# A change to a kernel

A Trainium2 kernel in raw Bass. Each change is traced through the code before it is run; then its result is given, and at the end why.

## The inputs

From the reference program:

~~~python
kernel_name = 'mk_decoder_preln_d2_seqx_r8_a3b781'
~~~

The reference program's inputs, by name, type and shape:

~~~text
x: float32 [8, 128, 256]
ctx_512: float32 [8, 128, 64]
L0_attn_W_attn: float32 [256, 768]
L0_attn_b_attn: float32 [768]
L0_attn_W_proj: float32 [256, 256]
L0_attn_b_proj: float32 [256]
L0_ffn_router_weight: float32 [256, 64]
L0_ffn_gate_proj: float32 [64, 256, 96]
L0_ffn_up_proj: float32 [64, 256, 96]
L0_ffn_down_proj: float32 [64, 96, 256]
L1_attn_Wq: float32 [256, 256]
L1_attn_bq: float32 [256]
L1_attn_Wk: float32 [64, 256]
L1_attn_bk: float32 [64]
L1_attn_Wv: float32 [64, 256]
L1_attn_bv: float32 [64]
L1_attn_Wo: float32 [256, 256]
L1_attn_bo: float32 [256]
L1_xattn_Wq: float32 [2048, 256]
L1_xattn_w_kc_q: float32 [16, 128, 192]
L1_xattn_w_kc_kv: float32 [16, 128, 64]
L1_xattn_W_qr: float32 [16, 192, 64]
L1_xattn_W_kr: float32 [16, 64, 64]
L1_xattn_Wo: float32 [256, 2048]
L1_ffn_gate_weight: float32 [16, 256]
L1_ffn_w_gate: float32 [16, 256, 176]
L1_ffn_w_up: float32 [16, 256, 176]
L1_ffn_w_down: float32 [16, 176, 256]
L1_ffn_ws_gate: float32 [256, 352]
L1_ffn_ws_up: float32 [256, 352]
L1_ffn_ws_down: float32 [352, 256]
~~~

## The kernel

This version passes the check below. Parts that the changes do not touch are left out, as marked.

~~~python
from contextlib import ExitStack
import concourse.bass as bass
from concourse import mybir
F32 = mybir.dt.float32
F32R = mybir.dt.float32r
BF16 = mybir.dt.bfloat16
I32 = mybir.dt.int32
U32 = mybir.dt.uint32
ALU = mybir.AluOpType
ACT = mybir.ActivationFunctionType
AX = mybir.AxisListType
B, S, D = 8, 128, 256
C = 64
KC = D // 128
PAIRS = B // 2
EPS = 1e-5
E0, I0, TOP0, CAP = 64, 96, 8, 128
NSLOT = E0 * CAP
NTOK = B * S
HX, KX, QX, RX = 16, 128, 192, 64
HQ = QX // 2
E1, I1, TOP1 = 16, 176, 4
NF, FH = E1 + 2, I1 // 2
RING = 4
class Chain:
    def __init__(self, eng, sem):
        self.eng, self.sem, self.n = eng, sem, 0
    def turn(self):
        self.eng.sem_clear(self.sem)
        self.n = 0
    def __call__(self, ins):
        self.n += 1
        ins.then_inc(self.sem, 1)
        self.eng.wait_ge(self.sem, self.n)
class Attention:
    def __init__(self, name, strips, dim, shared, causal, biased, scale):
        self.name, self.strips, self.dim, self.shared = name, strips, dim, shared
        self.causal, self.biased, self.scale = causal, biased, scale
        self.width = 128 // strips
        self.heads = 8 * strips
        self.jobs = [(half, row) for half in range(2) for row in range(strips)]
        self.kgroups = 2 if shared else 8
        self.kbanks = -(-self.kgroups // 4)
        self.banks = self.kbanks + 2
        self.bias = 3 * dim
        self.top = self.bias + (2 if biased else 0)
        self.rows = self.top + 2
    def head(self, half, row, g):
        return (self.strips * half + row) * 4 + g if self.shared else 4 * (4 * half + g) + row
L0 = Attention("a0", 4, 8, False, True, True, 8.0 ** -0.5)
X0 = Attention("x0", 4, 8, True, False, True, 8.0 ** -0.5)
L1 = Attention("a1", 2, 16, True, True, False, 16.0 ** -0.5)
XJ = HX // 4
class Phase:
    def __init__(self, sem, base, per):
        self.sem, self.base, self.per = sem, base, per
    def after(self):
        return {n: self.base.get(n, 0) + PAIRS * k for n, k in self.per.items()}
    def wait(self, eng, name, p, k):
        eng.wait_ge(self.sem[name], p * self.per[name] + (self.base.get(name, 0) + k))
PER_A = dict(stats=3, rstd=3, xn=2, xnt_ps=2, xnt_sb=2, qkv_ps=1, qkv_sb=2, kq_ps=L0.banks + X0.banks,
             kq_sb=L0.banks + X0.banks, s_ps=16, s_max=16, top=4, q2_ps=4, q2_sb=4, st_ps=16, st_exp=16, pv_ps=16,
             on_sb=1, ot_ps=1, ot_sb=1, pr_ps=1)
PER_B = dict(stats=3, rstd=3, xn=3, xnt_ps=3, xnt_sb=3, qkv_ps=1, qkv_sb=1, kq_ps=L1.banks, kq_sb=L1.banks,
             s_ps=4 + XJ, s_max=4 + XJ, top=2, q2_ps=2, q2_sb=2, st_ps=4 + XJ, st_exp=4 + XJ, pv_ps=4 + XJ,
             on_sb=1, ot_ps=1, ot_sb=1, pr_ps=2, kv_sb=1, kt_ps=1, kt_sb=1, qb_ps=XJ, rope=2 * XJ, rsum=2 * XJ, qk_ps=XJ, qk_sb=XJ,
             nm_ps=1, nm_sb=1, cn_sb=XJ, ct_ps=2, ct_sb=2)
OFF = {L0: dict(kq=0, s=0, q2=0), X0: dict(kq=L0.banks, s=8, q2=2), L1: dict(kq=0, s=0, q2=0)}
def attention_steps(a):
    half = len(a.jobs) // 2
    return ([("kq", a, n) for n in range(a.banks)]
            + [("s", a, n) for n in range(half)] + [("q2", a, 0)]
            + [("s", a, n) for n in range(half, 2 * half)] + [("q2", a, 1)]
            + [("st", a, n) for n in range(2 * half + 1)])
A_HEAD = [("prenorm",)]
A_STEPS = [("turn", 0), ("qkv", L0), *attention_steps(L0), ("out", 0), ("proj", 0), ("norm", X0),
           *attention_steps(X0), ("xout",), ("rnorm",), ("turn", 1), ("logits",), ("choose",), ("place",), ("weigh",),
           ("prenorm",), *[("scatter", j) for j in range(TOP0)]]
B_HEAD = [("gather", j) for j in range(TOP0)]
QUERIES = [step for n in range(XJ + 1) for step in
           ([("keys", n - 1)] if n >= 1 else []) + ([("big", n, 0), ("big", n, 1)] if n < XJ else [])]
B_STEPS = [("sum",), ("norm", L1), ("turn", 0), ("qkv", L1), *attention_steps(L1), ("out", 0), ("proj", 0),
           ("xnorm",), ("turn", 1), *QUERIES, *[("xs", n) for n in range(XJ)],
           ("xmax",), *[("xst", n) for n in range(XJ + 1)], ("xct", 0), ("xct", 1), ("xproj",), ("rnorm",), ("turn", 2),
           ("logits",), ("choose",)]
B_STEPS[-16:-8] = [x for pair in zip(B_STEPS[-16:-8], B_HEAD) for x in pair]
LENGTH = dict(turn=1.5, qkv=7, kq=1.2, s=1.4, q2=1.8, st=2.2, out=2.5, proj=3, norm=4, xout=2, rnorm=2.5, logits=1.5,
              choose=2, place=1, weigh=4, prenorm=1.5, scatter=0.1, gather=0.1, sum=6, xnorm=3, big=2.2, keys=2.5, xs=2,
              xmax=1.5, xst=2.8, xct=1.5, xproj=3.5)
LAG_A, LAG_B = 0.3, 0.3
def spans(steps):
    ends, t = [], 0.0
    for step in steps:
        t += LENGTH[step[0]]
        ends.append(t)
    return [(e - LENGTH[x[0]] / 2) / t for e, x in zip(ends, steps)], [e / t for e in ends]
def merged(a, b):
    marks = [(m, 0, x) for m, x in zip(spans(a)[0], a)] + [(m, 1, x) for m, x in zip(spans(b)[0], b)]
    return [(which, x) for _, which, x in sorted(marks, key=lambda m: m[:2])]
def two_streams(eng, head, steps, lag, do, turn=lambda: None):
    ends = spans(steps)[1]
    lead, tail = (sum(e <= at for e in ends) for at in (lag, 1 - lag))
    def both(a, pa, b, pb):
        for which, step in merged(a, b):
            do(*((0, pa) if which == 0 else (1, pb)), *step)
    turn()
    for u in range(2):
        for step in head:
            do(u, -1, *step)
    for step in steps[:lead]:
        do(0, 0, *step)
    with eng.Fori(0, PAIRS - 1) as p:
        turn()
        both(steps[lead:], p, steps[:tail], p)
        both(steps[:lead], p + 1, steps[tail:], p)
    turn()
    both(steps[lead:], PAIRS - 1, steps[:tail], PAIRS - 1)
    for step in steps[tail:]:
        do(1, PAIRS - 1, *step)
def next_batch(p):
    return None if isinstance(p, int) and p == PAIRS - 1 else p + 1
class Sems(dict):
    def __init__(self, nc, ctx, stage, names):
        self.make = lambda n: ctx.enter_context(nc.semaphore(f"{stage}_{n}"))
        self.names = names.split()
    def __missing__(self, n):
        assert n in self.names, n
        self[n] = self.make(n)
        return self[n]
sems = Sems
ROUTE_SEMS = "lg_ps top ex msk pos_ps idx xn_st scat done"
MOE_SEMS = ("credit xg0 xg1 xg2 xg3 wl0 wl1 wl2 wl3 xt_ps xt_sb h_ps sg a_sb y_ps y_sb yst0 yst1 yst2 yst3 slots")
FFN_SEMS = "free wl0 wl1 g_ps sg a_sb y_ps y_sb x_new"
def program(nc, t, out, stages):
    with ExitStack() as ctx:
        def sb(name, shape, dt=F32):
            return ctx.enter_context(nc.sbuf_tensor(name, shape, dt))
        bank = [ctx.enter_context(nc.psum_tensor(f"bank{n}", [128, 512], F32)) for n in range(8)]
        PA, PB, PC, PD = ([bank[4 * u + n] for u in range(2)] for n in range(4))
        x = sb("x", [128, B, D])
        ctxt = sb("ctxt", [128, B, C])
        ident = sb("ident", [128, 128])
        identb = sb("identb", [128, 128], BF16)
        maskq = sb("maskq", [128, 128], BF16)
        maskk = sb("maskk", [128, 128], BF16)
        alibi = sb("alibi", [128, 1])
        neghalf = sb("neghalf", [128, 1])
        eps = sb("eps", [128, 1])
        area0 = sb("area0", [128, KC * 3 * D + 3 * D])
        w_qkv0 = area0[:, 0:KC * 3 * D].rearrange("p (c n) -> p c n", c=KC)
        b_qkv0 = area0[:, KC * 3 * D:]
        w_pr0 = sb("w_pr0", [128, KC, D])
        b_pr0 = sb("b_pr0", [128, D])
        def two(name, shape, dt=F32):
            return [sb(f"{name}{u}", shape, dt) for u in range(2)]
        never = sb("never", [128, 128])
        neverT = sb("neverT", [128, 128])
        stats, mv, var, rstd = two("stats", [128, 6]), two("mv", [128, 2]), two("var", [128, 1]), two("rstd", [128, 1])
        xn, xnT = two("xn", [128, D]), two("xnT", [128, KC, 128])
        nmx, nmr = two("nmx", [128, 32]), two("nmr", [128, 32], F32R)
        qarea = two("qarea", [128, 8 * 128])
# ... lines 162 to 170 left out
        PT = two("PT", [128, 2, 4, 128])
# ... lines 172 to 185 left out
        ex = sb("ex", [128, E0])
        msk = sb("msk", [128, E0])
# ... lines 188 to 195 left out
        w8 = sb("w8", [128, B, 8])
# ... lines 197 to 209 left out
        yg = two("yg", [128, 8, D])
        w8c = sb("w8c", [128, 8])
# ... lines 212 to 231 left out
        def qkT(u, n):
            tile = qarea[u][0:C, :].rearrange("p (h t) -> p h t", h=8) if n < 2 else qk2[u][:]
            return tile[:, 4 * (n % 2):4 * (n % 2) + 4, :]
# ... lines 235 to 247 left out
        xn3 = nc.dram_tensor("xn3", [NTOK + 1, D], F32).ap()
        table = nc.dram_tensor("table", [NSLOT, 1], I32).ap()
        yrows = nc.dram_tensor("yrows", [NSLOT + 1, D], F32).ap()
        loaded = sems(nc, ctx, "load", "x ctx const w0 w1 fill")
        chains = sems(nc, ctx, "chain", "dve pool act")
        ready = sems(nc, ctx, "ready", "pads masks")
        stream = [sems(nc, ctx, f"s{u}", " ".join({**PER_A, **PER_B})) for u in range(2)]
        SA = [Phase(stream[u], {}, PER_A) for u in range(2)]
        SB = [Phase(stream[u], SA[u].after(), PER_B) for u in range(2)]
        fold = sems(nc, ctx, "fold", "ld0 ld1 ps sb free")
        r0 = sems(nc, ctx, "r0", ROUTE_SEMS)
        m0 = sems(nc, ctx, "m0", MOE_SEMS)
        c0 = sems(nc, ctx, "c0", "credit0 credit1 yg0 yg1")
        r1 = sems(nc, ctx, "r1", ROUTE_SEMS)
        f1 = sems(nc, ctx, "f1", FFN_SEMS)
        stored = ctx.enter_context(nc.semaphore("stored"))
# ... lines 264 to 266 left out
        N_W0, N_W1 = 5, len(consts1) + 5
        def at(tile, u, p):
            return tile[:, bass.ds(p * 2 + u, 1), :].rearrange("p a d -> p (a d)")
        def xb(b):
            return x[:, bass.ds(b, 1), :].rearrange("p a d -> p (a d)")
        block = ctx.enter_context(nc.Block())
        @block.sync
        def _(sp):
# ... lines 275 to 294 left out
            with sp.Fori(0, HX // 4) as hp:
                for v in range(2):
                    sp.wait_ge(fold["free"], hp * 2 + v + 1)
                    for dst, src in ((fq, "wq_x"), (fc, "w_kc_q"), (fr, "w_qr"), (fk, "w_kr"), (fv, "w_kc_kv"), (fo, "wo_x")):
                        sp.dma_start(dst[v], t[src][bass.ds(hp * 2 + v, 1)].rearrange("a p u n -> p (a u) n")) \
                            .then_inc(fold[f"ld{v}"], 16)
            def store_rows(u, p):
                SA[u].wait(sp, "xn", p, 2)
                sp.dma_start(xn3[0:NTOK, :].rearrange("(b p) d -> b p d", p=128)[bass.ds(p * 2 + u, 1)]
                             .rearrange("a p d -> (a p) d"), xn[u][:]).then_inc(r0["xn_st"], 16)
            with sp.Fori(0, PAIRS) as p:
                store_rows(0, p)
                store_rows(1, p)
            sp.wait_ge(r0["scat"], 16 * 8 * B)
            sp.wait_ge(loaded["fill"], 16 * 3)
            sp.dma_start(slots[:], table.rearrange("(p e) a -> p (e a)", e=E0)).then_inc(m0["slots"], 16)
            yv = yrows[0:NSLOT, :].rearrange("(p e) d -> e p d", e=E0)
            def load_expert(u, e):
                sp.dma_start(wgu[:, u, :, :], t["w_gu0"][bass.ds(e, 1)].rearrange("a (c p) n -> p (a c) n", p=128)) \
                    .then_inc(m0[f"wl{u}"], 16)
                sp.dma_start(wdn[:, u, :], t["L0_ffn_down_proj"][bass.ds(e, 1)].rearrange("a p d -> p (a d)")) \
                    .then_inc(m0[f"wl{u}"], 16)
            def store_expert(u, e):
                sp.wait_ge(m0["y_sb"], e + 1)
                sp.dma_start(yv[bass.ds(e, 1)].rearrange("a p d -> (a p) d"), ye[:, u, :]).then_inc(m0[f"yst{u}"], 16)
# ... lines 320 to 327 left out
            def load_ffn(u, e):
                sp.dma_start(wf[:, u], t["w_gu1"][bass.ds(e, 1)].rearrange("a (c p) n -> p (a c) n", p=128)) \
                    .then_inc(f1[f"wl{u}"], 16)
                sp.dma_start(wfd[:, u], t["w_d1"][bass.ds(e, 1)].rearrange("a (c p) n -> p (a c) n", p=FH)) \
                    .then_inc(f1[f"wl{u}"], 16)
# ... lines 333 to 345 left out
        def _(pool):
            chain = Chain(pool, chains["pool"])
            def norm_rstd(s, u, p, k):
                s[u].wait(pool, "stats", p, k)
                chain(pool.tensor_tensor(var[u][:], mv[u][:, 1:2], eps[:], ALU.add))
                pool.tensor_tensor(rstd[u][:], var[u][:], neghalf[:], ALU.pow).then_inc(stream[u]["rstd"], 1)
# ... lines 352 to 354 left out
            pool.wait_ge(loaded["w1"], 16 * N_W1)
            def step_a(u, p, what, a=None, n=None):
                if what == "prenorm":
                    if next_batch(p) is not None:
                        norm_rstd(SA, u, next_batch(p), 1)
                elif what == "norm":
                    norm_rstd(SA, u, p, 2)
                elif what == "rnorm":
                    norm_rstd(SA, u, p, 3)
                elif what == "scatter":
                    if a == 0:
                        pool.wait_ge(r0["idx"], p * 2 + u + 1)
                        if not (isinstance(p, int) and p == 0 and u == 0):
                            pool.wait_ge(r0["scat"], (p * 2 + u) * (16 * TOP0))
                        chain(pool.tensor_copy(idxw[:], at(idx8, u, p)))
                        chain(pool.tensor_copy(tokw[:], tokall[:, bass.ds(p * 2 + u, 1)]))
                    pool.indirect_dma_start(table[:, :], bass.IndirectOffsetOnAxis(idxw[:, a:a + 1], 0), tokw[:, :],
                                            None, bounds_check=NSLOT - 1, oob_is_err=False) \
                        .then_inc(r0["scat"], 16)
            two_streams(pool, A_HEAD, A_STEPS, LAG_A, step_a, chain.turn)
            pool.sem_inc(m0["credit"], RING)
            pool.wait_ge(m0["slots"], 16)
            pool.wait_ge(r0["xn_st"], 16 * B)
            with pool.Fori(0, E0 // RING) as i:
                chain.turn()
                for u in range(RING):
                    pool.wait_ge(m0["credit"], i * RING + u + 1)
                    chain(pool.tensor_copy(ixe[:, u, :], slots[:, bass.ds(i * RING + u, 1)]))
                    pool.indirect_dma_start(xe[:, u, :], None, xn3[:, :],
                                            bass.IndirectOffsetOnAxis(ixe[:, u, :], 0)).then_inc(m0[f"xg{u}"], 16)
            for u in range(RING):
                pool.wait_ge(m0[f"yst{u}"], 16 * (E0 // RING + 1))
            for u in range(2):
                pool.sem_inc(c0[f"credit{u}"], 1)
            def step_b(u, p, what, a=None, n=None):
                if what == "gather":
                    q = next_batch(p)
                    if q is None:
                        return
                    if a == 0:
                        pool.wait_ge(c0[f"credit{u}"], q + 1)
                        if not (isinstance(q, int) and q == 0 and u == 0):
                            pool.wait_ge(c0[f"yg{1 - u}"], (q + u) * (16 * TOP0))
                        chain(pool.tensor_copy(idxw[:], at(idx8, u, q)))
                    pool.indirect_dma_start(yg[u][:, a, :], None, yrows[:, :],
                                            bass.IndirectOffsetOnAxis(idxw[:, a:a + 1], 0)) \
                        .then_inc(c0[f"yg{u}"], 16)
                elif what == "norm":
                    norm_rstd(SB, u, p, 1)
                elif what == "xnorm":
                    norm_rstd(SB, u, p, 2)
                elif what == "rnorm":
                    norm_rstd(SB, u, p, 3)
                elif what == "keys":
                    for k in range(2):
                        SB[u].wait(pool, "rope", p, 2 * a + k + 1)
                        pool.tensor_tensor(rp[u][:, 2 * k], rp[u][:, 2 * k], rp[u][:, 2 * k + 1], ALU.add) \
                            .then_inc(stream[u]["rsum"], 1)
            two_streams(pool, B_HEAD, B_STEPS, LAG_B, step_b, chain.turn)
        @block.scalar
        def _(act):
            def copy(dst, src):
                return act.activation(dst, src, ACT.Copy)
            def turned(s, u, p, k):
                s[u].wait(act, "xnt_ps", p, k)
                copy(xnT[u][:], PD[u][:, 0:D].rearrange("p (c t) -> p c t", c=KC)).then_inc(stream[u]["xnt_sb"], 1)
            def attention(s, u, p, what, a, n):
                off, sg_ = OFF[a], stream[u]
                if what == "kq":
                    s[u].wait(act, "kq_ps", p, off["kq"] + n + 1)
                    g = min(4, a.kgroups) if n < a.kbanks else 4
                    dst = kT[u][:, 4 * n:4 * n + g, :] if n < a.kbanks else qT[u][:, 4 * (n - a.kbanks):4 * (n - a.kbanks) + 4, :]
                    copy(dst, (PC, PD)[n % 2][u][:, 0:128 * g].rearrange("p (g t) -> p g t", g=g)).then_inc(sg_["kq_sb"], 1)
                elif what == "q2":
                    s[u].wait(act, "q2_ps", p, off["q2"] + n + 1)
                    copy(qT[u][:, 4 * n:4 * n + 4, :], PD[u][:].rearrange("p (g t) -> p g t", g=4)).then_inc(sg_["q2_sb"], 1)
                elif what == "st" and n < len(a.jobs):
                    s[u].wait(act, "st_ps", p, off["s"] + n + 1)
                    if n >= 2:
# ... lines 434 to 436 left out
            def out_turned(s, u, p):
                s[u].wait(act, "ot_ps", p, 1)
                copy(onT[u][:], PD[u][:, 0:D].rearrange("p (c t) -> p c t", c=KC)).then_inc(stream[u]["ot_sb"], 1)
            chain = Chain(act, chains["act"])
            with act.Fori(0, HX // 2) as hp:
                for u in range(2):
# ... lines 443 to 447 left out
                    copy(weff[64 * u:64 * u + 64, bass.ds(hp, 1), :].rearrange("p a d -> p (a d)"),
                         bank[3 * u + 2][64 * u:64 * u + 64, 0:D]).then_inc(fold["sb"], 1)
            def step_a(u, p, what, a=None, n=None):
                if what == "turn":
                    turned(SA, u, p, a + 1)
                elif what in ("kq", "q2", "st"):
                    attention(SA, u, p, what, a, n)
                elif what == "out":
                    out_turned(SA, u, p)
                elif what == "choose":
                    act.wait_ge(r0["top"], p * 2 + u + 1)
                    act.activation(ex[:], lg[:], ACT.Exp, bias=nmax[:]).then_inc(r0["ex"], 1)
            two_streams(act, A_HEAD, A_STEPS, LAG_A, step_a)
            def turned_expert(e, u):
                act.wait_ge(m0["xt_ps"], e + 1)
                copy(xeT[:, u % 2], bank[6 + u % 2][:, 0:D].rearrange("p (c t) -> p c t", c=KC)).then_inc(m0["xt_sb"], 1)
            def gate_expert(e, u):
                act.wait_ge(m0["h_ps"], e + 1)
                act.activation(sg[:, u % 2, :], bank[u % 2][0:I0, 0:128], ACT.Silu).then_inc(m0["sg"], 1)
# ... lines 467 to 471 left out
            for u in range(RING):
                if u < RING - 1:
                    turned_expert(E0 - RING + u + 1, u + 1)
                gate_expert(E0 - RING + u, u)
            def step_b(u, p, what, a=None, n=None):
                sg_, s = stream[u], SB[u]
                if what == "turn":
                    if a == 2:
                        s.wait(act, "xnt_ps", p, 3)
                        copy(xT6[:, :, bass.ds(p * 2 + u, 1), :].rearrange("p c a t -> p c (a t)"),
                             PD[u][:, 0:D].rearrange("p (c t) -> p c t", c=KC))
                    turned(SB, u, p, a + 1)
                    if a == 1:
                        s.wait(act, "kt_ps", p, 1)
                        copy(kvT[u][:], PC[u][0:C, 0:128]).then_inc(sg_["kt_sb"], 1)
                elif what in ("kq", "q2", "st"):
                    attention(SB, u, p, what, a, n)
                elif what == "out":
                    out_turned(SB, u, p)
                elif what == "keys":
                    n = a
                    s.wait(act, "qk_ps", p, n + 1)
                    copy(qkT(u, n), (PC, PD)[n % 2][u][0:C, :].rearrange("p (h t) -> p h t", h=4)) \
                        .then_inc(sg_["qk_sb"], 1)
                elif what == "xmax":
                    s.wait(act, "nm_ps", p, 1)
                    copy(nmT[u][:], PD[u][0:HX, 0:128]).then_inc(sg_["nm_sb"], 1)
                elif what == "xst" and a < XJ:
                    n = a
                    s.wait(act, "st_ps", p, 4 + n + 1)
                    if n >= 2:
                        s.wait(act, "pv_ps", p, 4 + n - 1)
                    act.activation(PT[u][:, n % 2], (PA, PB)[n % 2][u][:].rearrange("p (g t) -> p g t", g=4), ACT.Exp) \
                        .then_inc(sg_["st_exp"], 1)
                elif what == "xct":
                    n = a
                    s.wait(act, "ct_ps", p, n + 1)
                    copy(cT[u][:, 4 * n:4 * n + 4, :], (PC, PD)[n][u][:].rearrange("p (h t) -> p h t", h=4)) \
                        .then_inc(sg_["ct_sb"], 1)
                elif what == "choose":
                    act.wait_ge(r1["top"], p * 2 + u + 1)
                    act.activation(ex[:, 0:E1], lgp[:, 0:E1], ACT.Exp, bias=nmax[:]).then_inc(r1["ex"], 1)
            two_streams(act, B_HEAD, B_STEPS, LAG_B, step_b)
            with act.Fori(0, NF // 2) as i:
                for u in range(2):
                    for th in range(2):
                        for f in range(2):
                            act.wait_ge(f1["g_ps"], i * 8 + u * 4 + th * 2 + f + 1)
                            act.wait_ge(f1["free"], i * 8 + u * 4 + th * 2 + f + 1)
                            act.activation(sgf[:, f, :], bank[2 * f][0:FH, :], ACT.Silu).then_inc(f1["sg"], 1)
        @block.tensor
        def _(pe):
            def norm_turn(s, u, p, k):
                s[u].wait(pe, "xn", p, k)
                for c in range(KC):
                    last = pe.transpose(PD[u][:, 128 * c:128 * c + 128], xn[u][:, 128 * c:128 * c + 128], ident[:])
                last.then_inc(stream[u]["xnt_ps"], 1)
            def rows_times(dst, lhs, w, lo, n):
                for c in range(KC):
                    last = pe.matmul(dst, lhs[:, c, :], w[:, c, lo:lo + n], start=(c == 0), stop=(c == KC - 1))
                return last
            def attention(s, u, p, what, a, n, queries, keys, values):
# ... lines 534 to 537 left out
                if what == "kq":
                    if n == 0:
                        s.wait(pe, "qkv_sb", p, 2 if a is X0 else 1)
                    if n >= 2:
                        s.wait(pe, "kq_sb", p, off["kq"] + n - 1)
# ... lines 543 to 563 left out
                elif what == "q2":
                    s.wait(pe, "top", p, off["q2"] + n + 1)
                    if n == 1:
                        s.wait(pe, "q2_sb", p, off["q2"] + 1)
# ... lines 568 to 606 left out
            def out_turn(s, u, p):
                s[u].wait(pe, "on_sb", p, 1)
                for c in range(KC):
                    last = pe.transpose(PD[u][:, 128 * c:128 * c + 128], on[u][:, 128 * c:128 * c + 128], ident[:])
                last.then_inc(stream[u]["ot_ps"], 1)
            def project(s, u, p, w):
                s[u].wait(pe, "ot_sb", p, 1)
                rows_times(PA[u][:, 0:D], onT[u], w, 0, D).then_inc(stream[u]["pr_ps"], 1)
# ... lines 615 to 617 left out
            pe.wait_ge(loaded["w1"], 16 * N_W1)
            pe.sem_inc(fold["free"], 2)
            def fold_pair(hp, v, turn):
                pe.wait_ge(fold[f"ld{v}"], turn * 96 + 96)
                for u in range(2):
                    if not (isinstance(hp, int) and hp == 0):
                        pe.wait_ge(fold["sb"], hp * 2 + u - 1)
                    for c in range(KC):
                        pe.matmul(bank[3 * u][:, QX * c:QX * c + QX], fq[v][:, u, 128 * c:128 * c + 128], fc[v][:, u, :],
                                  start=True, stop=True)
                    for half in range(2):
                        pe.matmul(bank[3 * u + 1][0:HQ, C * half:C * half + C], fr[v][:, u, HQ * half:HQ * half + HQ],
                                  fk[v][:, u, :], start=True, stop=True)
                    last = pe.matmul(bank[3 * u + 2][64 * u:64 * u + 64, 0:D], fv[v][:, u, :], fo[v][:, u, :],
                                     start=True, stop=True)
                    last.then_inc(fold["ps"], 1)
                pe.wait_ge(fold["ps"], hp * 2 + 2)
                pe.sem_inc(fold["free"], 1)
            for v in range(2):
                fold_pair(v, v, 0)
            with pe.Fori(1, HX // 4) as i:
                for v in range(2):
                    fold_pair(i * 2 + v, v, i)
            pe.wait_ge(fold["sb"], HX)
            def step_a(u, p, what, a=None, n=None):
                if what == "turn":
                    norm_turn(SA, u, p, a + 1)
                elif what == "qkv":
                    SA[u].wait(pe, "xnt_sb", p, 1)
                    rows_times(PA[u][:], xnT[u], w_qkv0, 0, 2 * D)
                    rows_times(PB[u][:, 0:D], xnT[u], w_qkv0, 2 * D, D).then_inc(stream[u]["qkv_ps"], 1)
                elif what in ("kq", "s", "q2", "st"):
                    attention(SA, u, p, what, a, n, qpad[u], kpad[u] if a is L0 else kpadx[u][:],
                              vx[u] if a is L0 else vc[u])
                elif what == "out":
                    out_turn(SA, u, p)
                elif what == "proj":
                    project(SA, u, p, w_pr0)
                elif what == "logits":
                    SA[u].wait(pe, "xnt_sb", p, 2)
                    rows_times(PA[u][:, 0:E0], xnT[u], w_rt0, 0, E0).then_inc(r0["lg_ps"], 1)
                elif what == "place":
                    pe.wait_ge(r0["msk"], p * 2 + u + 1)
                    pe.matmul(PB[u][:, 0:E0], tri[:], msk[:], start=True, stop=False)
                    pe.matmul(PB[u][:, 0:E0], ones[:], macc[:], start=False, stop=True).then_inc(r0["pos_ps"], 1)
            two_streams(pe, A_HEAD, A_STEPS, LAG_A, step_a)
            def turn_expert(e, u, i):
                v = u % 2
                pe.wait_ge(m0[f"xg{u % RING}"], (i + u // RING) * 16 + 16)
                if not (isinstance(e, int) and e < 2):
                    pe.wait_ge(m0["xt_sb"], e - 1)
                for c in range(KC):
                    last = pe.transpose(bank[6 + v][:, 128 * c:128 * c + 128], xe[:, u % RING, 128 * c:128 * c + 128], ident[:])
                last.then_inc(m0["xt_ps"], 1)
            def inner(e, u, i):
                v = u % 2
                pe.wait_ge(m0["xt_sb"], e + 1)
                pe.sem_inc(m0["credit"], 1)
                pe.wait_ge(m0[f"wl{u}"], i * 32 + 32)
                for k in range(2):
                    for c in range(KC):
                        last = pe.matmul(bank[v][0:I0, 128 * k:128 * k + 128], wgu[:, u, c, I0 * k:I0 * k + I0],
                                         xeT[:, v, c, :], start=(c == 0), stop=(c == KC - 1))
                last.then_inc(m0["h_ps"], 1)
            def outer(e, u):
                pe.wait_ge(m0["a_sb"], e + 1)
                if not (isinstance(e, int) and e < 2):
                    pe.wait_ge(m0["y_sb"], e - 1)
                pe.matmul(bank[2 + u % 2][:, 0:D], aT[:, u % 2, :], wdn[:, u % RING, :], start=True, stop=True) \
                    .then_inc(m0["y_ps"], 1)
            def experts(i):
                for u in range(RING):
                    first, last = isinstance(i, int) and i == 0, isinstance(i, int) and i == E0 // RING - 1
                    e = i * RING + u
                    if not (last and u == RING - 1):
                        turn_expert(e + 1, u + 1, i)
                    inner(e, u, i)
                    if not (first and u == 0):
                        outer(e - 1, (u - 1) % RING)
# ... lines 697 to 701 left out
            outer(E0 - 1, RING - 1)
            def step_b(u, p, what, a=None, n=None):
                s, sg_ = SB[u], stream[u]
                if what == "turn":
# ... lines 706 to 742 left out
                elif what == "xs":
# ... lines 744 to 747 left out
                    elif n == 0:
                        s.wait(pe, "rope", p, 2 * XJ)
                    for h in range(4):
                        last = pe.matmul((PA, PB)[n % 2][u][:, 128 * h:128 * h + 128], qkT(u, n)[:, h, :], kvT[u][:],
                                         start=True, stop=True)
                    last.then_inc(sg_["s_ps"], 1)
                elif what == "xmax":
                    s.wait(pe, "s_max", p, 4 + XJ)
                    pe.transpose(PD[u][0:HX, 0:128], nmx[u][:, 0:HX], ident[:]).then_inc(sg_["nm_ps"], 1)
                elif what == "xst":
# ... lines 758 to 779 left out
                elif what == "xct":
                    n = a
                    s.wait(pe, "cn_sb", p, XJ)
                    for h in range(4):
                        last = pe.transpose((PC, PD)[n][u][:, 128 * h:128 * h + 128],
# ... lines 785 to 791 left out
                elif what == "logits":
                    s.wait(pe, "xnt_sb", p, 3)
                    rows_times(PB[u][:, 0:E1], xnT[u], w_rt1, 0, E1).then_inc(r1["lg_ps"], 1)
            two_streams(pe, B_HEAD, B_STEPS, LAG_B, step_b)
            pe.wait_ge(r1["done"], B)
            def ffn_inner(step, u, th, f):
                if not (isinstance(step, int) and step == 0):
                    pe.wait_ge(f1["a_sb"], step * 2 + f - 1)
                for k in range(2):
                    for c in range(KC):
                        last = pe.matmul(bank[2 * f + k][0:FH, :], wf[:, u, c, I1 * k + FH * f:I1 * k + FH * f + FH],
                                         xT6[:, c, 4 * th:4 * th + 4, :].rearrange("p b t -> p (b t)"),
                                         start=(c == 0), stop=(c == KC - 1))
                last.then_inc(f1["g_ps"], 1)
            def ffn_outer(step, u, th, quarters):
                pe.wait_ge(f1["a_sb"], step * 2 + 2)
                for q in quarters:
                    if not (isinstance(step, int) and step == 0):
                        pe.wait_ge(f1["y_sb"], step * 4 + q - 3)
                    for f in range(2):
                        last = pe.matmul(bank[4 + q][:, 0:D], af[th][:, f, 128 * q:128 * q + 128], wfd[:, u, f, :],
                                         start=(f == 0), stop=(f == 1))
                    last.then_inc(f1["y_ps"], 1)
            def ffn_turn(i):
                for u in range(2):
                    pe.wait_ge(f1[f"wl{u}"], i * 32 + 32)
                    for th in range(2):
                        step = i * 4 + u * 2 + th
                        for f in range(2):
                            ffn_inner(step, u, th, f)
                            if not (isinstance(i, int) and step == 0):
                                ffn_outer(step - 1, u if th else 1 - u, 1 - th, (2 * f, 2 * f + 1))
# ... lines 824 to 828 left out
        def _(dve):
            chain = Chain(dve, chains["dve"])
            def norm(s, u, p, k):
                chain(dve.bn_stats(stats[u][:], at(x, u, p)))
                dve.bn_aggr(mv[u][:], stats[u][:]).then_inc(stream[u]["stats"], 1)
                s[u].wait(dve, "rstd", p, k)
                return (at(x, u, p), mv[u][:, 0:1], rstd[u][:], ALU.subtract, ALU.mult)
            def split(dst, src, dim, heads, highs, low, last_sem=None):
                step = highs[1] - highs[0]
                for at_ in highs:
                    high = dve.tensor_copy(dst[:, :, at_:at_ + dim].bitcast(F32R), src)
                chain(high)
                return dve.tensor_tensor(dst[:, :, low:low + dim], src, dst[:, :, highs[0]:highs[0] + dim], ALU.subtract)
            def maxima(s, u, p, a, n):
# ... lines 843 to 850 left out
                if row == w - 1:
# ... lines 852 to 855 left out
                    dve.tensor_tensor(q[:, :, a.top + 1], m, q[:, :, a.top], ALU.subtract) \
                        .then_inc(stream[u]["top"], 1)
            def weighted(s, u, p, a, dst):
                w = a.dim + 1
                pv = PC[u][:, 0:w * a.heads].rearrange("p (h w) -> p h w", w=w)
                s[u].wait(dve, "pv_ps", p, OFF[a]["s"] + len(a.jobs))
                chain(dve.reciprocal(rden[u][:, 0:a.heads], pv[:, :, a.dim]))
                return dve.tensor_tensor(dst.rearrange("p (h d) -> p h d", d=a.dim), pv[:, :, 0:a.dim],
                                         rden[u][:, 0:a.heads].unsqueeze(2).broadcast_to([128, a.heads, a.dim]),
                                         ALU.mult)
# ... lines 866 to 890 left out
            def heads(ap, dim):
                return ap.rearrange("p (h c) -> p h c", c=dim)
            def step_a(u, p, what, a=None, n=None):
                s = SA
                if what == "prenorm":
# ... lines 896 to 898 left out
                    if not (isinstance(p, int) and p == -1):
                        dve.wait_ge(r0["xn_st"], (p * 2 + u + 1) * 16)
                    dve.tensor_scalar(xn[u][:], *ln).then_inc(stream[u]["xn"], 1)
                elif what == "qkv":
                    s[u].wait(dve, "qkv_ps", p, 1)
# ... lines 904 to 909 left out
                elif what == "out":
                    weighted(s, u, p, a=L0, dst=on[u][:]).then_inc(stream[u]["on_sb"], 1)
                elif what == "proj":
                    s[u].wait(dve, "pr_ps", p, 1)
                    chain(dve.tensor_tensor(tmp[u][:], PA[u][:, 0:D], b_pr0[:], ALU.add))
                    chain(dve.tensor_tensor(at(x, u, p), at(x, u, p), tmp[u][:], ALU.add))
                elif what == "norm":
                    cb = heads(at(ctxt, u, p), 8)
                    chain(split(kpadx[u], cb, 8, 8, (0, 16), 8))
                    chain(dve.tensor_copy(vc[u][:, :, 0:8], cb))
                    chain(dve.tensor_scalar(xn[u][:], *norm(s, u, p, 2)))
                    xv = xn[u][:].rearrange("p (h r g c) -> p h r g c", h=2, r=4, g=4)
                    qv = qpad[u].rearrange("p (h g r) c -> p h g r c", h=2, g=4)
                    for half in range(2):
                        src, dst = xv[:, half].rearrange("p r g c -> p g r c"), qv[:, half]
                        dve.tensor_copy(dst[:, :, :, 0:8].bitcast(F32R), src)
                        chain(dve.tensor_copy(dst[:, :, :, 8:16].bitcast(F32R), src))
                        last = dve.tensor_tensor(dst[:, :, :, 16:24], src, dst[:, :, :, 0:8], ALU.subtract)
                    last.then_inc(stream[u]["qkv_sb"], 1)
                elif what == "xout":
                    chain(weighted(s, u, p, X0, tmp[u][:]))
                    chain(dve.tensor_tensor(at(x, u, p), at(x, u, p), tmp[u][:], ALU.add))
                elif what == "rnorm":
                    dve.tensor_scalar(xn[u][:], *norm(s, u, p, 3)).then_inc(stream[u]["xn"], 1)
                elif what == "choose":
                    dve.wait_ge(r0["lg_ps"], p * 2 + u + 1)
                    chain(dve.tensor_copy(lg[:], PA[u][:, 0:E0]))
                    chain(dve.max(top8[:], lg[:]))
                    dve.tensor_scalar(nmax[:], top8[:, 0:1], -1.0, None, ALU.mult).then_inc(r0["top"], 1)
                    chain(dve.match_replace(lg2[:], top8[:], lg[:], -3e38))
                    dve.tensor_tensor(msk[:], lg[:], lg2[:], ALU.not_equal).then_inc(r0["msk"], 1)
                elif what == "weigh":
                    dve.wait_ge(r0["msk"], p * 2 + u + 1)
                    dve.wait_ge(r0["ex"], p * 2 + u + 1)
                    chain(dve.tensor_tensor(wk[:], ex[:], msk[:], ALU.mult))
                    chain(dve.tensor_reduce(den[:], wk[:], AX.X, ALU.add))
                    chain(dve.reciprocal(den[:], den[:]))
                    dve.wait_ge(r0["pos_ps"], p * 2 + u + 1)
                    chain(dve.scalar_tensor_tensor(keep[:], PB[u][:, 0:E0], float(CAP), msk[:], ALU.is_lt, ALU.mult))
                    chain(dve.scalar_tensor_tensor(slm[:], PB[u][:, 0:E0], float(E0), eplus1[:], ALU.mult, ALU.add))
                    chain(dve.tensor_tensor(slm[:], slm[:], keep[:], ALU.mult))
                    chain(dve.max(s8[:], slm[:]))
                    chain(dve.tensor_scalar(zz[:], s8[:], 0.0, float(NSLOT + 1), ALU.is_equal, ALU.mult))
                    dve.scalar_tensor_tensor(at(idx8, u, p), s8[:], -1.0, zz[:], ALU.add, ALU.add).then_inc(r0["idx"], 1)
                    chain(dve.scalar_tensor_tensor(wk[:], wk[:], den[:], keep[:], ALU.mult, ALU.mult))
                    chain(dve.tensor_tensor(eq[:], slm[:].unsqueeze(1).broadcast_to([128, 8, E0]),
                                            s8[:].unsqueeze(2).broadcast_to([128, 8, E0]), ALU.is_equal))
                    chain(dve.tensor_tensor(eq[:], eq[:], wk[:].unsqueeze(1).broadcast_to([128, 8, E0]), ALU.mult))
                    chain(dve.tensor_reduce(at(w8, u, p), eq[:], AX.X, ALU.add))
                    chain(dve.tensor_tensor(macc[:], macc[:], msk[:], ALU.add))
            two_streams(dve, A_HEAD, A_STEPS, LAG_A, step_a, chain.turn)
            for u in range(RING):
                dve.sem_inc(m0[f"yst{u}"], 16)
            def gated(e, u):
                dve.wait_ge(m0["sg"], e + 1)
                dve.tensor_tensor(aT[:, u % 2, :], sg[:, u % 2, :], bank[u % 2][0:I0, 128:256], ALU.mult) \
                    .then_inc(m0["a_sb"], 1)
            def result(e, u, i):
                dve.wait_ge(m0["y_ps"], e + 1)
                dve.wait_ge(m0[f"yst{u}"], i * 16 + 16)
                dve.tensor_copy(ye[:, u, :], bank[2 + u % 2][:, 0:D]).then_inc(m0["y_sb"], 1)
            for u in range(RING):
                gated(u, u)
                if u >= 1:
                    result(u - 1, u - 1, 0)
            with dve.Fori(1, E0 // RING) as i:
                for u in range(RING):
                    e = i * RING + u
                    gated(e, u)
                    result(e - 1, (u - 1) % RING, i if u >= 1 else i - 1)
            result(E0 - 1, RING - 1, E0 // RING - 1)
            def step_b(u, p, what, a=None, n=None):
                s, sg_ = SB, stream[u]
                if what == "sum":
                    chain(dve.tensor_copy(w8c[:], at(w8, u, p)))
                    dve.wait_ge(c0[f"yg{u}"], (p + 1) * (16 * TOP0))
                    for j in range(TOP0):
                        chain(dve.scalar_tensor_tensor(at(x, u, p), yg[u][:, j, :], w8c[:, j:j + 1], at(x, u, p), ALU.mult,
                                                       ALU.add))
                    dve.sem_inc(c0[f"credit{u}"], 1)
                elif what == "norm":
                    dve.tensor_scalar(xn[u][:], *norm(s, u, p, 1)).then_inc(sg_["xn"], 1)
                elif what == "qkv":
                    s[u].wait(dve, "qkv_ps", p, 1)
                    chain(dve.tensor_tensor(qk1[:], PA[u][:, 0:320], b_qkv1[:, 0:320], ALU.add))
                    dve.tensor_tensor(vx1[u][:, :, 0:16], heads(PA[u][:, 320:384], 16), heads(b_qkv1[:, 320:384], 16), ALU.add)
                    dve.tensor_tensor(heads(ra1[:], 16), heads(qk1[:], 16),
                                      cos1[:].unsqueeze(1).broadcast_to([128, 20, 16]), ALU.mult)
                    pairs = qk1[:].rearrange("p (h c t) -> p h c t", c=8, t=2)
                    rpairs = rb1[:].rearrange("p (h c t) -> p h c t", c=8, t=2)
                    spairs = sin1[:].rearrange("p (c t) -> p c t", t=2)
                    dve.tensor_tensor(rpairs[:, :, :, 0], pairs[:, :, :, 1],
                                      spairs[:, :, 0].unsqueeze(1).broadcast_to([128, 20, 8]), ALU.mult)
                    chain(dve.tensor_tensor(rpairs[:, :, :, 1], pairs[:, :, :, 0],
                                            spairs[:, :, 1].unsqueeze(1).broadcast_to([128, 20, 8]), ALU.mult))
                    chain(dve.tensor_tensor(qk1[:], ra1[:], rb1[:], ALU.add))
                    chain(split(kpad1[u], heads(qk1[:, 256:320], 16), 16, 4, (0, 32), 16))
                    split(qpad1[u], heads(qk1[:, 0:256], 16), 16, 16, (0, 16), 32).then_inc(sg_["qkv_sb"], 1)
                elif what == "s":
                    maxima(s, u, p, a, n)
                elif what == "out":
                    weighted(s, u, p, a=L1, dst=on[u][:]).then_inc(sg_["on_sb"], 1)
                elif what == "proj":
                    s[u].wait(dve, "pr_ps", p, 1)
                    chain(dve.tensor_tensor(tmp[u][:], PA[u][:, 0:D], b_pr1[:], ALU.add))
                    chain(dve.tensor_tensor(at(x, u, p), at(x, u, p), tmp[u][:], ALU.add))
                elif what == "xnorm":
                    dve.tensor_scalar(xn[u][:], *norm(s, u, p, 2)).then_inc(sg_["xn"], 1)
                    cb = at(ctxt, u, p)
                    dve.tensor_tensor(kvr[u][:, 0:C], cb, cosk[:], ALU.mult)
                    dve.tensor_tensor(ka[:, 0:C // 2], cb[:, C // 2:C], sink[:, 0:C // 2], ALU.mult)
                    chain(dve.tensor_tensor(ka[:, C // 2:C], cb[:, 0:C // 2], sink[:, C // 2:C], ALU.mult))
                    dve.tensor_tensor(kvr[u][:, 0:C], kvr[u][:, 0:C], ka[:], ALU.add).then_inc(sg_["kv_sb"], 1)
                elif what == "big" and n == 1:
                    n = a
                    s[u].wait(dve, "qb_ps", p, n + 1)
# ... lines 1026 to 1028 left out
                    for k, (src, tab) in enumerate(((lo, cosq[:, 0]), (hi, sinq[:, 0]), (hi, cosq[:, 1]), (lo, sinq[:, 1]))):
                        last = dve.tensor_tensor(rp[u][:, k], src, tab.unsqueeze(1).broadcast_to([HQ, 4, 128]), ALU.mult)
                        if k % 2:
                            last.then_inc(sg_["rope"], 1)
# ... lines 1033 to 1048 left out
                elif what == "rnorm":
                    dve.tensor_scalar(xn[u][:], *norm(s, u, p, 3)).then_inc(sg_["xn"], 1)
                elif what == "choose":
                    dve.wait_ge(r1["lg_ps"], p * 2 + u + 1)
                    chain(dve.tensor_copy(lgp[:, 0:E1], PB[u][:, 0:E1]))
                    chain(dve.max(top8[:], lgp[:, 0:E1]))
                    chain(dve.memset(top8[:, TOP1:8], -3e38))
                    dve.tensor_scalar(nmax[:], top8[:, 0:1], -1.0, None, ALU.mult).then_inc(r1["top"], 1)
                    chain(dve.match_replace(lgp2[:], top8[:], lgp[:], -2e38))
                    chain(dve.tensor_tensor(msk[:, 0:E1], lgp[:, 0:E1], lgp2[:, 0:E1], ALU.not_equal))
                    dve.wait_ge(r1["ex"], p * 2 + u + 1)
                    chain(dve.tensor_reduce(den[:], ex[:, 0:E1], AX.X, ALU.add))
                    chain(dve.reciprocal(den[:], den[:]))
                    dve.scalar_tensor_tensor(at(dw[:, :, 0:E1], u, p), ex[:, 0:E1], den[:],
                                             msk[:, 0:E1], ALU.mult, ALU.mult).then_inc(r1["done"], 1)
            two_streams(dve, B_HEAD, B_STEPS, LAG_B, step_b, chain.turn)
            dve.wait_ge(r1["done"], B)
            dve.sem_inc(f1["free"], 2)
            def ffn_gated(step, th, f):
                dve.wait_ge(f1["sg"], step * 2 + f + 1)
                m = dve.tensor_tensor(af[th][:, f, :], sgf[:, f, :], bank[2 * f + 1][0:FH, :], ALU.mult)
                m.then_inc(f1["a_sb"], 1)
            def ffn_add(step, u, th, quarters):
                for q in quarters:
                    dve.wait_ge(f1["y_ps"], step * 4 + q + 1)
                    dve.scalar_tensor_tensor(x[:, 4 * th + q, :], bank[4 + q][:, 0:D], dwc[:, u, 4 * th + q:4 * th + q + 1],
                                             x[:, 4 * th + q, :], ALU.mult, ALU.add).then_inc(f1["y_sb"], 1)
            def ffn_turn(i):
                for u in range(2):
                    for th in range(2):
                        step = i * 4 + u * 2 + th
                        for f in range(2):
                            ffn_gated(step, th, f)
                            dve.wait_ge(f1["a_sb"], step * 2 + f + 1)
                            dve.sem_inc(f1["free"], 1)
                            if not (isinstance(i, int) and step == 0):
                                ffn_add(step - 1, u if th else 1 - u, 1 - th, (2 * f, 2 * f + 1))
                        if th == 0:
                            chain(dve.tensor_copy(dwc[:, u, :], dw[:, :, bass.ds(i * 2 + u, 1)].rearrange("p b a -> p (b a)")))
# ... lines 1088 to 1101 left out
    def angles(n, dim):
        inv = (1.0 / 10000.0 ** (np.arange(0, dim, 2, dtype=np.float32) / np.float32(dim))).astype(np.float32)
        return np.repeat((np.arange(n, dtype=np.float32)[:, None] * inv[None, :]).astype(np.float32), 2, axis=1)
# ... lines 1105 to 1122 left out
    def by_group(a):
        return a.reshape(*a.shape[:-1], 2, 2, 4, 16).swapaxes(-3, -2).reshape(*a.shape)
    def pairs(a):
        return a.reshape(HX // 2, 2, *a.shape[1:]).transpose(0, 2, 1, 3)
# ... lines 1127 to 1144 left out
def kernel(**inputs):
# ... lines 1146 to 1156 left out
    for name, a in host.items():
        arrays[f"in_{name}"] = a
        t[name] = nc.dram_tensor(f"in_{name}", a.shape, _mybir.dt.from_np(a.dtype), kind="ExternalInput").ap()
    out = nc.dram_tensor("out_x", (B, S, D), F32, kind="ExternalOutput").ap()
# ... lines 1161 to 1164 left out
~~~

## The check

Each version is built for the chip and then run in the instruction-level simulator with its race detector on. The run must end, and the outputs must be finite and agree with the reference within bounds. A version can fail by a data race, a semaphore race, a deadlock, NaN or inf, wrong values, a read of memory that it has not written, or a refusal by the build. The simulator fills memory that was never written with NaN and refuses most reads of bytes that still belong to an earlier tile. The race detector takes semaphore waits and drains, with what follows from them, as order. Queue order serves between TensorE's matmuls and transposes, except in the row-tile case below; on another engine it does not order a compute instruction's write after an earlier compute instruction's read, whatever the distance. It also counts as data races, when nothing orders them, two engines on one PSUM bank and 32-partition quadrant, reads included; two matmuls from different row tiles of one tiling mode into one bank and quadrant; and two Pool instructions in which different Q7 cores both read or both write the same 16 partitions, the cores being counted from each operand's start partition. A wait on an engine's compute instruction covers its earlier compute instructions. Most reads of SBUF or PSUM bytes last written under another tensor's name are refused, padding included.

## Change 1, to the kernel above

~~~diff
--- before.py
+++ after.py
@@ -74,16 +74,17 @@
             + [("st", a, n) for n in range(2 * half + 1)])
 A_HEAD = [("prenorm",)]
 A_STEPS = [("turn", 0), ("qkv", L0), *attention_steps(L0), ("out", 0), ("proj", 0), ("norm", X0),
-           *attention_steps(X0), ("xout",), ("rnorm",), ("turn", 1), ("logits",), ("choose",), ("place",), ("weigh",),
-           ("prenorm",), *[("scatter", j) for j in range(TOP0)]]
-B_HEAD = [("gather", j) for j in range(TOP0)]
+           *attention_steps(X0), ("xout",), ("rnorm",), ("turn", 1), ("logits",), ("choose",), ("prenorm",),
+           ("place",), ("weigh",), *[("scatter", j) for j in range(TOP0)]]
+GATHERS = [("gather", j) for j in range(TOP0)]
+B_HEAD = [*GATHERS, ("sum",), ("prenorm",)]
 QUERIES = [step for n in range(XJ + 1) for step in
            ([("keys", n - 1)] if n >= 1 else []) + ([("big", n, 0), ("big", n, 1)] if n < XJ else [])]
-B_STEPS = [("sum",), ("norm", L1), ("turn", 0), ("qkv", L1), *attention_steps(L1), ("out", 0), ("proj", 0),
+B_STEPS = [("turn", 0), ("qkv", L1), *attention_steps(L1), ("out", 0), ("proj", 0),
            ("xnorm",), ("turn", 1), *QUERIES, *[("xs", n) for n in range(XJ)],
-           ("xmax",), *[("xst", n) for n in range(XJ + 1)], ("xct", 0), ("xct", 1), ("xproj",), ("rnorm",), ("turn", 2),
-           ("logits",), ("choose",)]
-B_STEPS[-16:-8] = [x for pair in zip(B_STEPS[-16:-8], B_HEAD) for x in pair]
+           ("xmax",), *[("xst", n) for n in range(XJ + 1)], ("sum",), ("xct", 0), ("xct", 1), ("xproj",), ("rnorm",),
+           ("turn", 2), ("prenorm",), ("logits",), ("choose",)]
+B_STEPS[-21:-13] = [x for pair in zip(B_STEPS[-21:-13], GATHERS) for x in pair]
 LENGTH = dict(turn=1.5, qkv=7, kq=1.2, s=1.4, q2=1.8, st=2.2, out=2.5, proj=3, norm=4, xout=2, rnorm=2.5, logits=1.5,
               choose=2, place=1, weigh=4, prenorm=1.5, scatter=0.1, gather=0.1, sum=6, xnorm=3, big=2.2, keys=2.5, xs=2,
               xmax=1.5, xst=2.8, xct=1.5, xproj=3.5)
@@ -128,7 +129,7 @@
         self[n] = self.make(n)
         return self[n]
 sems = Sems
-ROUTE_SEMS = "lg_ps top ex msk pos_ps idx xn_st scat done"
+ROUTE_SEMS = "free0 free1 lg_ps top ex msk pos_ps idx xn_st scat done"
 MOE_SEMS = ("credit xg0 xg1 xg2 xg3 wl0 wl1 wl2 wl3 xt_ps xt_sb h_ps sg a_sb y_ps y_sb yst0 yst1 yst2 yst3 slots")
 FFN_SEMS = "free wl0 wl1 g_ps sg a_sb y_ps y_sb x_new"
 def program(nc, t, out, stages):
@@ -399,8 +400,9 @@
                     pool.indirect_dma_start(yg[u][:, a, :], None, yrows[:, :],
                                             bass.IndirectOffsetOnAxis(idxw[:, a:a + 1], 0)) \
                         .then_inc(c0[f"yg{u}"], 16)
-                elif what == "norm":
-                    norm_rstd(SB, u, p, 1)
+                elif what == "prenorm":
+                    if next_batch(p) is not None:
+                        norm_rstd(SB, u, next_batch(p), 1)
                 elif what == "xnorm":
                     norm_rstd(SB, u, p, 2)
                 elif what == "rnorm":
@@ -644,6 +646,7 @@
                     norm_turn(SA, u, p, a + 1)
                 elif what == "qkv":
                     SA[u].wait(pe, "xnt_sb", p, 1)
+                    pe.wait_ge(r0[f"free{u}"], p + 1)
                     rows_times(PA[u][:], xnT[u], w_qkv0, 0, 2 * D)
                     rows_times(PB[u][:, 0:D], xnT[u], w_qkv0, 2 * D, D).then_inc(stream[u]["qkv_ps"], 1)
                 elif what in ("kq", "s", "q2", "st"):
@@ -947,6 +950,7 @@
                     dve.wait_ge(r0["pos_ps"], p * 2 + u + 1)
                     chain(dve.scalar_tensor_tensor(keep[:], PB[u][:, 0:E0], float(CAP), msk[:], ALU.is_lt, ALU.mult))
                     chain(dve.scalar_tensor_tensor(slm[:], PB[u][:, 0:E0], float(E0), eplus1[:], ALU.mult, ALU.add))
+                    dve.sem_inc(r0[f"free{u}"], 1)
                     chain(dve.tensor_tensor(slm[:], slm[:], keep[:], ALU.mult))
                     chain(dve.max(s8[:], slm[:]))
                     chain(dve.tensor_scalar(zz[:], s8[:], 0.0, float(NSLOT + 1), ALU.is_equal, ALU.mult))
@@ -957,6 +961,8 @@
                     chain(dve.tensor_tensor(eq[:], eq[:], wk[:].unsqueeze(1).broadcast_to([128, 8, E0]), ALU.mult))
                     chain(dve.tensor_reduce(at(w8, u, p), eq[:], AX.X, ALU.add))
                     chain(dve.tensor_tensor(macc[:], macc[:], msk[:], ALU.add))
+            for u in range(2):
+                dve.sem_inc(r0[f"free{u}"], 1)
             two_streams(dve, A_HEAD, A_STEPS, LAG_A, step_a, chain.turn)
             for u in range(RING):
                 dve.sem_inc(m0[f"yst{u}"], 16)
@@ -981,14 +987,22 @@
             def step_b(u, p, what, a=None, n=None):
                 s, sg_ = SB, stream[u]
                 if what == "sum":
-                    chain(dve.tensor_copy(w8c[:], at(w8, u, p)))
-                    dve.wait_ge(c0[f"yg{u}"], (p + 1) * (16 * TOP0))
+                    q = next_batch(p)
+                    if q is None:
+                        return
+                    chain(dve.tensor_copy(w8c[:], at(w8, u, q)))
+                    dve.wait_ge(c0[f"yg{u}"], q * (16 * TOP0) + 16 * TOP0)
                     for j in range(TOP0):
-                        chain(dve.scalar_tensor_tensor(at(x, u, p), yg[u][:, j, :], w8c[:, j:j + 1], at(x, u, p), ALU.mult,
+                        chain(dve.scalar_tensor_tensor(at(x, u, q), yg[u][:, j, :], w8c[:, j:j + 1], at(x, u, q), ALU.mult,
                                                        ALU.add))
                     dve.sem_inc(c0[f"credit{u}"], 1)
-                elif what == "norm":
-                    dve.tensor_scalar(xn[u][:], *norm(s, u, p, 1)).then_inc(sg_["xn"], 1)
+                elif what == "prenorm":
+                    if next_batch(p) is None:
+                        return
+                    ln = norm(s, u, next_batch(p), 1)
+                    if not (isinstance(p, int) and p == -1):
+                        s[u].wait(dve, "xnt_ps", p, 3)
+                    dve.tensor_scalar(xn[u][:], *ln).then_inc(sg_["xn"], 1)
                 elif what == "qkv":
                     s[u].wait(dve, "qkv_ps", p, 1)
                     chain(dve.tensor_tensor(qk1[:], PA[u][:, 0:320], b_qkv1[:, 0:320], ALU.add))
~~~

### Trace

1. The hunks, in order.
 - A_STEPS: `("prenorm",)` moves ahead of `place` and `weigh`.
 - B_HEAD gains `sum` and `prenorm`. B_STEPS loses the leading `sum` and `norm`, gains `sum` before `xct` and `prenorm` after `("turn", 2)`, and the gather slice becomes `[-21:-13]`.
 - ROUTE_SEMS gains `free0 free1`.
 - Pool `step_b`: `norm` becomes `prenorm` on `next_batch(p)`.
 - PE A `qkv`: wait on `free{u}` for `p + 1`.
 - DVE `weigh`: `sem_inc(free{u})` after the two PB reads. Before the A loop, one increment per u.
 - DVE B: `sum` works on q = p+1. `prenorm` writes `xn[u]` after waiting on `xnt_ps`, p, 3.

2. Gather slice. From the end: choose -1, logits -2, prenorm -3, turn2 -4, rnorm -5, xproj -6, xct -7 and -8, sum -9, xst -10 to -14, xmax -15, xs -16 to -19, keys(3) -20, big(3,1) -21. The slice takes big(3,1), keys(3), four xs, xmax and xst(0). Eight steps pair with eight gathers, and gather 7 precedes sum.

3. Does A's PE `qkv` overwrite PB before `weigh` has read it? `xn` for p+1 now arrives before `weigh`, so the old order is gone. PE waits `r0[f"free{u}"]` for p+1. At p=0 the initial increment gives 1. At p=1 the value 2 needs weigh(u,0); at p=3 the value 4 needs weigh(u,2). The increment follows `chain(... slm ...)`, whose wait covers both that PB read and the `keep` read before it. Only DVE increments this semaphore, and nothing clears it. PA is read by `chain(dve.tensor_copy(lg[:], PA...))` in choose, earlier still. The access is closed by that wait.

4. Could the new wait deadlock? weigh(u,p) needs pos_ps from place(u,p), which PE issues before qkv(u,p+1). place needs msk from choose. DVE's prenorm in between needs rstd from Pool and `xn_st` at (2p+u+1)*16. SP's store needs only xn of rnorm, already given. No cycle forms.

5. A's `xn[u]` overwrite. PE's turn 1 reads it, then logits increments lg_ps, and choose waits lg_ps before prenorm. The DMA read is covered by the printed `xn_st` wait. Lines 896 to 898 are left out and unchanged. Store(1,p) waits on stream 1's later rnorm, so it cannot fill the count of prenorm(0,p).

6. Shared msk, ex and lg in A. Only 1.5 units now lie between choose and place, while the other stream is 0.3 of the whole away. Its choose therefore does not fall between choose and weigh of this stream. weigh waits ex and pos_ps, so the readers on ACT and PE are done before the next choose.

7. B head. Pool for u=0 has credit0 = 1, issues eight gathers, then runs norm_rstd. DVE's sum waits yg0 >= 0*128+128, adds into x, raises credit0 to 2, and prenorm runs bn_stats and waits rstd at base 12+1. Pool for u=1 waits yg0 >= 128, then gathers. PE and ACT find no branch for these names in the printed lines; PE's partly left-out step_b chain is not guessed at.
 Is `xn` free in the head, where the xnt_ps wait is skipped? sum waited on yg, issued after Pool's `wait_ge(r0["xn_st"], 16 * B)`, so the stores are done. The A transposes were covered by lg_ps.

8. Counts in the B loop. Gather q=1 waits credit 2, given by sum q=0; q=3 waits 4, given by sum q=2. yg targets are 128, 256, 384 and 512. With p=3, next_batch is None, so Pool and DVE both skip gather, sum and prenorm. In total four gathers, sums and prenorms run per stream, matching PER_B: stats 3 and xn 3 per trip.

9. idxw alternation. B's length is about 115.7, so lead ends after the st steps (32.3) and tail after gather 6 (80.1). In the first merge, stream 0's gathers sit near 0.42 to 0.61; stream 1's begin near 0.84 and gather 7 falls in the second merge. The order therefore stays 0, 1, 0, 1. Each rewrite of idxw after B's first waits for the other stream's full 128, so it never meets a gather in flight. Stream 0's gather q needs yg1 >= 128q, issued in the preceding trip.

10. `sum` on x(u,q) while batch p is still in work: `at(tile,u,p)` selects row 2p+u, so q's rows are disjoint from those of batch p. A's last reads of that row were on DVE and many chain waits lie between. Each add is chained, and bn_stats follows in prenorm.

11. The small tiles. Rewriting mv: bn_stats is chained first, which covers rnorm's tensor_scalar reading mv and rstd. Pool rewrites rstd only after `stats`, whose increment follows that read on DVE. Pool's var rewrite follows its earlier pow through rstd, then stats.

12. B's `xn[u]` in prenorm follows `xnt_ps` p,3, the transposes of turn 2. Does PE's turn 0 of p+1 then overwrite PD while ACT copies it to xT6 and xnT? PE's logits waits `xnt_sb` p,3 before turn 0, and the xT6 copy precedes the counted copy. xnT is rewritten by ACT only after xnt_ps of p+1, which follows the logits matmuls on PE.

13. The riskiest place: prenorm now precedes choose in B, so xn(p+1) no longer implies that choose has read `PB[u][:, 0:E1]`, and B has no `free`. What writes PB next? DVE's `qkv` reads only `PA[u][:, 0:384]`; the PE lines for it are left out. PE's `kq` at n=0 waits `qkv_sb`, which DVE raises in qkv(p+1), after choose(p)'s chained lgp copy. The score steps come after kq, so their PB writes are ordered. For PA, the printed rnorm and prenorm increments come after xproj's step on DVE. The body of xproj is left out.

14. Between phases. Expert writes to bank 1 (PB[0]) follow idx, scat, slots and xg, and idx comes after the PB reads. PD[0] is bank 3: B's first transpose needs head prenorm's xn, which DVE issues after result(63). Two lazily created semaphores keep the total under the 256 on the core, of which some are reserved.

15. The new orders are each met by a wait, and the counts agree for first, middle and last trips. The riskiest access is B's logits bank PB, closed by `s.wait(pe, "qkv_sb", p, 2 if a is X0 else 1)`; in A the same place is closed by `free`. A pass is forecast, with the remaining doubt in the left-out PE lines.

Verdict before the run: it passes the check (chance of passing: 86 in 100).

### Result

The version passed the check.

## Why change 1 passed

A near version failed with a data race:

~~~text
PsumBankConflict: PSUM bank conflict (core 0): PE WRITE(bank1) and the earlier DVE READ(bank1) both use PSUM bank 1, partitions 0-31, and nothing orders them: the earlier instruction is DVE instruction #165 and engine PE is only synchronized with DVE instructions through #160.
[cut]
~~~

From that version to this one:

~~~diff
--- before.py
+++ after.py
@@ -130,5 +130,5 @@
         return self[n]
 sems = Sems
-ROUTE_SEMS = "lg_ps top ex msk pos_ps idx xn_st scat done"
+ROUTE_SEMS = "free0 free1 lg_ps top ex msk pos_ps idx xn_st scat done"
 MOE_SEMS = ("credit xg0 xg1 xg2 xg3 wl0 wl1 wl2 wl3 xt_ps xt_sb h_ps sg a_sb y_ps y_sb yst0 yst1 yst2 yst3 slots")
 FFN_SEMS = "free wl0 wl1 g_ps sg a_sb y_ps y_sb x_new"
@@ -647,4 +647,5 @@
                 elif what == "qkv":
                     SA[u].wait(pe, "xnt_sb", p, 1)
+                    pe.wait_ge(r0[f"free{u}"], p + 1)
                     rows_times(PA[u][:], xnT[u], w_qkv0, 0, 2 * D)
                     rows_times(PB[u][:, 0:D], xnT[u], w_qkv0, 2 * D, D).then_inc(stream[u]["qkv_ps"], 1)
@@ -950,4 +951,5 @@
                     chain(dve.scalar_tensor_tensor(keep[:], PB[u][:, 0:E0], float(CAP), msk[:], ALU.is_lt, ALU.mult))
                     chain(dve.scalar_tensor_tensor(slm[:], PB[u][:, 0:E0], float(E0), eplus1[:], ALU.mult, ALU.add))
+                    dve.sem_inc(r0[f"free{u}"], 1)
                     chain(dve.tensor_tensor(slm[:], slm[:], keep[:], ALU.mult))
                     chain(dve.max(s8[:], slm[:]))
@@ -960,4 +962,6 @@
                     chain(dve.tensor_reduce(at(w8, u, p), eq[:], AX.X, ALU.add))
                     chain(dve.tensor_tensor(macc[:], macc[:], msk[:], ALU.add))
+            for u in range(2):
+                dve.sem_inc(r0[f"free{u}"], 1)
             two_streams(dve, A_HEAD, A_STEPS, LAG_A, step_a, chain.turn)
             for u in range(RING):
~~~

The easiest place to break is stream 0's PB. `PB[0]` is `bank[1]`, which holds the `place` result that `weigh` reads through `PB[u][:, 0:E0]`. The next batch's `qkv` also writes it, with `rows_times(PB[u][:, 0:D], ...)`.

In the kernel before the change, `("prenorm",)` came after `weigh`. The DVE increment of `xn`, which PE needs for `turn` 0, therefore implied that those reads were done. The change puts prenorm before `place`, so `xn` no longer says anything about them.

The near version had the move without the guard. Its message names a PE write and the earlier DVE read #165 on bank 1, with PE synchronized only through #160. The message prints no source lines; the pair is likely the `qkv` write and the `keep` or `slm` read.

In this version `pe.wait_ge(r0[f"free{u}"], p + 1)` supplies the order. `dve.sem_inc(r0[f"free{u}"], 1)` stands after the chained `slm` read, whose wait covers `keep` too. One increment before the streams lets p = 0 through; p = 3 needs 4, that is 1 plus three weighs.

The deciding rule is in the check and the message: two engines on one PSUM bank and quadrant must be ordered. The Trainium skill's PSUM page says the same of the hardware. This version on a chip: not run.

The trace in hindsight. The forecast was right. Step 3 decided it: it asked whether `qkv` can overwrite PB before `weigh` reads it, and closed that with the `free` wait and the counts 1, 2 and 4, which recount correctly. The near version's message shows this was the real risk. Step 2's slice, step 8's targets up to 512 and step 9's 115.7, 32.3 and 80.1 also recount correctly.

Steps 5, 7 and 13 touch left-out lines and say so. Step 13 leaves open whether B's unseen PE `qkv` lines meet the logits bank early, and what the unseen body of `xproj` does with PA. The pass settles that doubt for the simulator only.

To carry over. When a step that releases the next batch moves ahead of a step still reading a PSUM bank, check which increment had ordered those reads before the bank's next writer, and whether a new wait, primed for the first trip, replaces it.
